# Paged grouped-query attention layer followed by a low-rank expert layer

A Trainium2 kernel in raw Bass, and a series of changes to it. Each change is traced through the code, then its result is given.

The kernel runs 4 head groups of 8 token tiles, each tile holding 4 batch rows and 8 row-head pairs. For a pair, the tensor engine forms scores in `SX`, the vector engine adds the mask and takes a minimum, the scalar engine exponentiates into `probs`, and the tensor engine transposes `probs` through `PT` and `pT` to weigh the values into `O`. The gpsimd engine gathers cached values into `v_rows` and computes the rotary sums, while the sync engine loads weights and pages and carries each tile's running sum between `y_dram` and `y_tile`. After the last group a second stage adds its own projection to `y_all` and stores the output. Counting semaphores order everything, several of them given an initial credit.

## The inputs

The reference program's inputs, by name, type and shape:

~~~text
x: float32 [32, 32, 512]
itok_Bx16_0_63: int32 [32, 16]
itok_B_207_1644: int32 [32]
itok_B_0_7: int32 [32]
L0_cond_Wq: float32 [4096, 512]
L0_cond_Wk: float32 [1024, 512]
L0_cond_Wv: float32 [1024, 512]
L0_cond_Wo: float32 [512, 4096]
L0_cond_q_norm_w: float32 [128]
L0_cond_k_norm_w: float32 [128]
L0_cond_k_cache: float32 [64, 32, 8, 128]
L0_cond_v_cache: float32 [64, 32, 8, 128]
L1_cond_W: float32 [512, 512]
L1_cond_Wr: float32 [8, 512]
L1_cond_A: float32 [8, 16, 512]
L1_cond_B: float32 [8, 512, 16]
~~~

## The kernel

This version passes the check below. Parts that the changes do not touch are left out, as marked.

~~~python
from contextlib import ExitStack
import concourse.bass as bass
from concourse import mybir
ALU = mybir.AluOpType
ACT = mybir.ActivationFunctionType
AX = mybir.AxisListType
F32 = mybir.dt.float32
F32R = mybir.dt.float32r
I32 = mybir.dt.int32
BF16 = mybir.dt.bfloat16
P = 128
BATCH, SEQ, HID = 32, 32, 512
D, HQ, HK = 128, 32, 8
PAGES, PSIZE, NPP = 64, 32, 16
L = NPP * PSIZE
REP = HQ // HK
GK = 2
GROUPS = HK // GK
TILES = BATCH * SEQ // P
ROWS = P // SEQ
PAIRS = ROWS * GK
KC = HID // P
LC = L // P
PPC = P // PSIZE
KEYS = L + SEQ
HALVES = 10
PARTS = GROUPS * HALVES + 4
UNITS = PAGES // 8
UNIT_PAGES = PAGES // UNITS
NBLK = 3
GQ = GK * REP
TOKENS_CACHED = PAGES * PSIZE
SCALE = 1.0 / float(D) ** 0.5
EPS = 1e-6
BIG = 1e30
E_, R_ = 8, 16
ER = E_ * R_
MAGIC = 12582912.0
TWO_PI_1, TWO_PI_2, TWO_PI_3 = 6.28125, 0.0019350051879882812, 3.019916050561733e-07
PI_LOW = 3.1415925
# ... lines 41 to 50 left out
def program(nc, xT, x, kv, wqkv, wo, block_table, seqlens, lang, qw, kw, inv_freq, w1T, aT, bT, out, y_dram):
    kT_dram = nc.dram_tensor("kT_pages", (GROUPS * PAGES, D, 2 * GK * PSIZE), F32, kind="Internal").ap()
    mask_dram = nc.dram_tensor("mask_rows", (BATCH, KEYS), BF16, kind="Internal").ap()
    ctx = ExitStack()
    with ctx:
        sb = lambda n, s, d=F32: ctx.enter_context(nc.sbuf_tensor(n, s, d))
        pb = lambda n, s: ctx.enter_context(nc.psum_tensor(n, s, F32))
        sem = lambda n: ctx.enter_context(nc.semaphore(n))
# ... lines 59 to 68 left out
        rope_v = sb("rope_v", [P, 512])
        squares = sb("squares", [P, 512], BF16)
        sumsq = sb("sumsq", [P, NBLK, REP])
        meansq = sb("meansq", [P, REP])
        rstd = sb("rstd", [P, REP])
        q_rot = sb("q_rot", [P, 512])
        k_rot = sb("k_rot", [P, GK * D])
        v_next = sb("v_next", [P, GK * D])
        v_new = sb("v_new", [P, GK * D])
        qT_hi = sb("qT_hi", [P, GK, ROWS, REP, SEQ], F32R)
        qT_lo = sb("qT_lo", [P, GK, ROWS, REP, SEQ], F32R)
        kT = sb("kT", [P, ROWS, NPP + 1, 2, GK, SEQ], F32R)
        v_rows = sb("v_rows", [P, ROWS, LC, GK * D])
        kn = sb("kn", [P, 2, GK * D])
        k_split = sb("k_split", [P, UNIT_PAGES, 2, GK, PSIZE], F32R)
        scores = sb("scores", [P, 2, KEYS])
        min_all = sb("min_all", [P, PAIRS])
        probs = sb("probs", [P, 2, L + P])
        den = sb("den", [P, PAIRS])
        rden = sb("rden", [P, PAIRS])
        pT = sb("pT", [P, L + P])
        oT_hi = sb("oT_hi", [P, GQ, P], F32R)
        oT_lo = sb("oT_lo", [P, GQ, P], F32R)
        mask = sb("mask", [P, ROWS, KEYS], BF16)
        y_tile = sb("y_tile", [P, HID])
        ident = sb("ident", [P, P])
        cos = sb("cos", [P, TILES, D // 2])
        sin = sb("sin", [P, TILES, D // 2])
        table = sb("table", [P, 4, D])
        norm_w = sb("norm_w", [P, 2, D])
        warm = sb("warm", [P, 1])
        minus_half = sb("minus_half", [P, REP])
        row_i = sb("row_i", [BATCH, 1], I32)
# ... lines 102 to 105 left out
        lang_t = sb("lang_t", [P, TILES])
        v_base = sb("v_base", [P, BATCH * LC])
        step_idx = sb("step_idx", [P, ROWS * LC], I32)
        pages = sb("pages", [1, BATCH * NPP], I32)
        expert = sb("expert", [P, E_])
        mask_w = sb("mask_w", [P, 2, D])
        SX = pb("SX", [P, 1536])
        PT = pb("PT", [P, 1024])
        O = pb("O", [P, 512])
        PROJ = pb("PROJ", [P, 512])
        MISC = pb("MISC", [P, 512])
        names = ("consts_in bt_in pages_in ident_ready iota_ready setup trig const_ready idx_ready scratch_free "
                 "stage0_in stage1_in w_hi_ready w_lo_ready xT_in x_hi_ready x_ready y_init y_in y_added y_stored "
                 "proj_done raw_ready sq_ready ms_ready pow_ready uv_ready sum_ready rot_ready table_ready "
                 "kT_new_done kT_new_hi_ready kT_new_ready q_turned qT_hi_ready qT_ready v_new_ready "
                 "kn0a_in kn0b_in kn_in ku_done ku_hi ku_ready ku_stored mask_made mask_stored mask0_in mask1_in "
                 "s_done min_ready exp_done rden_ready probs_ready "
                 "pT_done pT_ready pv_done o_hi_ready o_ready y_done "
                 "l1_turned l1_thi l1_tlo l1_h l1_hcopy l1_g l1_e l1_gh l1_ghT l1_ghThi l1_ghTlo "
                 "l1_base l1_sum l1_out trig_w step_idx_ready base_ready warm").split()
        sm = {n: sem(n) for n in names}
        v_in = [sem(f"v_in{b}") for b in range(ROWS)]
        kT_in = [sem(f"kT_in{b}") for b in range(ROWS)]
        l1_y_in = [sem(f"l1_y{b}_in") for b in range(ROWS)]
        freq = y_tile[:, 288:288 + D // 2]
        seq_i = y_tile.bitcast(I32)[:, 352:352 + BATCH]
        lang_i = y_tile.bitcast(I32)[:, 384:384 + BATCH]
        CREDIT = 1
        MIN_CREDIT = 2
        credits = [sm[n] for n in ("o_ready", "y_added", "exp_done", "y_done", "pv_done")]
        y_all = v_rows[:, :, :, :].rearrange("p b c n -> p (b c n)").rearrange("p (t n) -> p t n", t=TILES)
        h_all = probs[:, :, :].rearrange("p a n -> p (a n)")[:, 0:TILES * (ER + E_)].rearrange("p (t n) -> p t n", t=TILES)
        gh = scores[:, :, :].rearrange("p a n -> p (a n)")[:, 0:TILES * ER].rearrange("p (t n) -> p t n", t=TILES)
        pair_gt = rope_u[:, :].rearrange("p (t e f) -> p t e f", t=TILES, e=E_)
        pair_eq = rope_v[:, :].rearrange("p (t e f) -> p t e f", t=TILES, e=E_)
        lg = raw[:, 0:64].rearrange("p (t e) -> p t e", t=TILES)
        lower = raw[:, 64:128].rearrange("p (e f) -> p e f", e=E_)
        rank = raw[:, 128:192].rearrange("p (t e) -> p t e", t=TILES)
        gate = raw[:, 192:256].rearrange("p (t e) -> p t e", t=TILES)
        top = raw[:, 256:264]
        total = raw[:, 264:272]
        expo = raw[:, 272:336].rearrange("p (t e) -> p t e", t=TILES)
        y_rows = y_dram.rearrange("(t p) n -> t p n", p=P)
        v_half = kv.rearrange("n (z m) -> (n z) m", z=2)
        def three_pass(out_ps, lhs, rhs, n, first=0, stop_at=None):
            mm = None
            for c in range(first, first + n):
                (ah, al), (bh, bl) = lhs(c), rhs(c)
                for k, (a, b) in enumerate(((ah, bh), (ah, bl), (al, bh))):
                    mm = nc.tensor.matmul(out_ps, a, b, start=(c == 0 and k == 0), stop=(c == stop_at and k == 2))
            return mm
        bank = lambda k: SX[:, k * 512:(k + 1) * 512]
        wide = [bank(0), bank(1), bank(2), PT[:, 0:512], PT[:, 512:1024], O[:, :]]
        narrow = [PROJ, MISC]
        y_turned = lambda t: lambda c: (wo_hi[:, t, c * P:(c + 1) * P], wo_lo[:, t, c * P:(c + 1) * P])
        NP1 = NPP + 1
        SX_AT = (512 - 9 * SEQ, 1024 - 8 * SEQ)
        def parts_of_score(p):
            if p % 2 == 0:
                return (0, 9), (9, NP1)
            return (8, NP1), (0, 8)
        def new_rows(b):
            return slice(L - b * SEQ, L - b * SEQ + P)
        def unit_views(ps, dst):
            src = ps.rearrange("p (h q s) -> p h q s", h=GK, q=UNIT_PAGES)
            return src, [dst[:, :, z, :, :].rearrange("p q h s -> p h q s") for z in range(2)]
        first_units = kT[:, :, :, :, :, :].rearrange("p b j z h s -> p (b j) z h s")
        def unit_split(u, startup):
            return first_units[:, u * UNIT_PAGES:(u + 1) * UNIT_PAGES] if startup else k_split[:, :, :, :, :]
        HI_AT = ((6, 1), (6, 2), (6, 4), (6, 5), (6, 7), (7, 1), (0, 0), (0, 1), (0, 3), (0, 4))
        LO_AT = ((6, 2), (6, 3), (6, 5), (6, 6), (7, 0), (7, 2), (0, 1), (0, 2), (0, 4), (0, 5))
        L1_HI_AT = ((6, 1), (6, 2), (6, 3), (6, 6))
        L1_LO_AT = ((6, 2), (6, 3), (6, 4), (6, 7))
        WO_FIRST = 2 * NBLK
        def half_parts(m):
            if m < WO_FIRST:
                c = 2 * (m % 2)
                return tuple(w[:, m // 2, c:c + 2, :] for w in (w_hi, w_lo))
            c = 2 * (m - WO_FIRST)
            return tuple(w[:, c:c + 2, :] for w in (wo_hi, wo_lo))
        def l1_parts(m):
            if m < 2:
# ... lines 188 to 191 left out
        def l1_stage(m):
# ... lines 193 to 195 left out
            if m == 2:
                return flat[:, 0:KC * (ER + E_)].rearrange("p (c n) -> p c n", c=KC)
            return flat[:, 0:HID]
        BLOCK_AT = (1, 3, 5)
        L1_SUB = 10
        def unit_at(t, p):
            if not isinstance(t, int):
                return t + 1 if p == 1 else None
            if t == 0:
                return {2: 0, 3: 1}.get(p)
            return t + 1 if t < TILES - 1 and p == 1 else None
        def next_tile(g, t):
            return (g + 1, 0) if isinstance(t, int) and t == TILES - 1 else (g, t + 1)
        block = ctx.enter_context(nc.Block())
        @block.sync
        def _(sp):
            for s in credits:
                sp.sem_inc(s, CREDIT)
            sp.sem_inc(sm["min_ready"], MIN_CREDIT)
            sp.sem_inc(sm["y_stored"], 16)
            page = [sp.alloc_register(f"page{j}") for j in range(NPP)]
            def load_half(g, m):
                src = (wqkv[bass.ds(g * NBLK + m // 2, 1), :, :] if m < WO_FIRST
                       else wo[bass.ds(g * 2 + (m - WO_FIRST) // 2, 1), :, :])
                c = m % 2
                sp.dma_start(stage[:, c, :, :], src.rearrange("a p n -> p (a n)").rearrange("p (c n) -> p c n", c=KC)
                             [:, 2 * c:2 * c + 2, :]).then_inc(sm["stage1_in" if c else "stage0_in"], 16)
            def next_half(g, m):
                sp.wait_ge(sm["w_lo_ready"], g * HALVES + m - 1)
                sp.nop(nofuse=True)
                load_half(g, m)
# ... lines 227 to 240 left out
            def load_mask(i, t, half):
# ... lines 242 to 244 left out
                sp.dma_start(mask[:, 2 * half:2 * half + 2, :].rearrange("p b n -> p (b n)"),
                             rows.to_broadcast([P, 2 * KEYS])).then_inc(sm["mask1_in" if half else "mask0_in"], 16)
            def load_kn(n, g, u):
                sp.wait_ge(sm["ku_done"], n)
# ... lines 249 to 271 left out
            sp.wait_ge(sm["mask_made"], 1)
            sp.dma_start(mask_dram[:, :], y_tile.bitcast(BF16)[0:BATCH, 0:KEYS]).then_inc(sm["mask_stored"], 16)
            sp.wait_ge(sm["pages_in"], 16)
            sp.wait_ge(sm["ku_stored"], 16 * UNITS)
            for b in range(ROWS):
# ... lines 277 to 281 left out
                if b == 0:
                    sp.wait_ge(sm["mask_stored"], 16)
                    for half in range(2):
                        sp.dma_start(mask[:, 2 * half:2 * half + 2, :].rearrange("p b n -> p (b n)"),
                                     mask_dram[2 * half:2 * half + 2, :].rearrange("(a b) n -> a (b n)", a=1)
                                     .to_broadcast([P, 2 * KEYS])).then_inc(sm["mask1_in" if half else "mask0_in"], 16)
            next_half(0, 6)
            next_half(0, 7)
# ... lines 290 to 292 left out
            def body(g, t, final):
# ... lines 294 to 299 left out
                    load_kn(n_unit, g + 1, 0)
                if not final and fixed and t == TILES - 2:
                    next_half(g + 1, 0)
                    next_half(g + 1, 1)
                if final and fixed and t == TILES - 2:
                    for m in range(2):
                        sp.wait_ge(sm["w_lo_ready"], GROUPS * HALVES + m - 1)
                        sp.dma_start(stage[:, m, :, :], w1T.rearrange("p (c n) -> p c n", c=KC)[:, 2 * m:2 * m + 2, :]
                                     ).then_inc(sm["stage1_in" if m else "stage0_in"], 16)
                sp.wait_ge(sm["y_stored"], (i + 1) * 16)
                sp.nop(nofuse=True)
                sp.dma_start(y_tile[:, :], y_rows[bass.ds(t, 1), :, :].rearrange("a p n -> p (a n)")
                             ).then_inc(sm["y_in"], 16)
                if not last:
                    if fixed and t == TILES - 1:
                        sp.wait_ge(sm["ku_stored"], (g + 2) * 16 * UNITS)
                    load_pages(i + 1, gn, tn, 0)
                if not (final and fixed and t >= TILES - 2):
                    load_x(i + 2, (t + 2) % TILES if fixed else t + 2)
# ... lines 319 to 366 left out
                sp.dma_start(y_rows[bass.ds(t, 1), :, :].rearrange("a p n -> p (a n)"), y_tile[:, :]
                             ).then_inc(sm["y_stored"], 16)
            walk(sp, body)
            out_rows = out.rearrange("b s n -> (b s) n").rearrange("(t p) n -> t p n", p=P)
            for t in range(TILES):
                sp.wait_ge(sm["l1_sum"], t + 1)
                sp.dma_start(out_rows[t, :, :], y_all[:, t, :]).then_inc(sm["l1_out"], 16)
            sp.wait_ge(sm["l1_out"], 16 * TILES)
        @block.tensor
        def _(pe):
# ... lines 377 to 404 left out
            def q_of(b, h):
                return tuple(q[:, h, b, :, :].rearrange("p r s -> p (r s)") for q in (qT_hi, qT_lo))
            def score(i, p):
# ... lines 408 to 416 left out
                for k, (j0, j1) in enumerate(parts_of_score(p)):
                    pe.wait_ge(sm["min_ready"], n + 1 + k)
                    k_hi, k_lo = (kT[:, b, j0:j1, z, h, :] for z in range(2))
                    at = SX_AT[p % 2] + j0 * SEQ
                    mm = three_pass(SX[:, at:at + (j1 - j0) * SEQ], lambda c: (q_hi, q_lo), lambda c: (k_hi, k_lo), 1, 0, 0)
                mm.then_inc(sm["s_done"], 1)
            def turn_probs(i, p):
                b = p // GK
                pe.wait_ge(sm["probs_ready"], i * PAIRS + p + 1)
                for c in range(LC):
                    nc.tensor.transpose(PT[:, c * P:(c + 1) * P], probs[:, p % 2, c * P:(c + 1) * P], ident[:, :])
                nc.tensor.transpose(PT[:, L:L + P], probs[:, p % 2, new_rows(b)], ident[:, :]
                                    ).then_inc(sm["pT_done"], 1)
            def weigh(i, p):
                b, h = p // GK, p % GK
                pe.wait_ge(sm["pT_ready"], i * PAIRS + p + 1)
                pe.wait_ge(sm["o_ready"], CREDIT + i * PAIRS + p)
                if h == 0:
                    pe.wait_ge(v_in[b], (i + 1) * 16 * LC)
                if p == 0:
                    pe.wait_ge(sm["v_new_ready"], i + 1)
                for c in range(LC):
                    nc.tensor.matmul(O[:, 0:P], v_rows[:, b, c, h * D:(h + 1) * D], pT[:, c * P:(c + 1) * P],
                                     start=c == 0, stop=False)
                cols = slice(h * D, (h + 1) * D)
                rows = slice(b * SEQ, (b + 1) * SEQ)
                nc.tensor.matmul(O[:, 0:P], v_new[rows, cols], pT[rows, L:L + P], start=False, stop=True
                                 ).then_inc(sm["pv_done"], 1)
            def project_out(i, h, wcount):
# ... lines 446 to 470 left out
            def body(g, t, final):
                i = g * TILES + t
                fixed = isinstance(t, int)
                end_of_group = fixed and t == TILES - 1
                last = final and end_of_group
                wcount = g * HALVES + (HALVES if end_of_group else 0)
                fill = [[(0, c) for c in range(KC)], [(1, 0), (1, 1)], [(1, 2), (1, 3)],
                        [(2, 0), (2, 1)], [(2, 2), (2, 3)], [], []]
                for p in range(PAIRS - 1):
                    turn_probs(i, p)
                    if p + 2 < PAIRS:
                        score(i, p + 2)
                    for k, c in fill[p] if not last else []:
                        proj(i + 1, k, (c, 1), wcount)
                    u = unit_at(t, p)
                    if u is not None and not final:
                        n = UNITS + g * UNITS + u
                        pe.wait_ge(sm["kn_in"], (n + 1 - UNITS) * 16)
                        pe.wait_ge(sm["y_added"], CREDIT + i)
                        pe.wait_ge(sm["ku_ready"], n)
                        turn_unit(MISC, kn)
                    if not last and p == 4:
                        pe.wait_ge(sm["y_added"], CREDIT + i)
                        if not final:
                            if fixed:
                                pe.wait_ge(sm["ku_ready"], UNITS + g * UNITS + min(t + 2, UNITS))
                            else:
                                pe.wait_ge(sm["ku_ready"], UNITS + g * UNITS + t + 2)
                        turn_q(i + 1, 0)
                    if not last and p == 5:
                        pe.wait_ge(sm["qT_ready"], (i + 1) * GK + 1)
                        turn_k(i + 1)
                    weigh(i, p)
                    if not last and p == PAIRS - 2:
                        score(i + 1, 0)
                        pe.wait_ge(sm["raw_ready"], (i + 1) * NBLK + NBLK)
                        turn_q(i + 1, 1)
                turn_probs(i, PAIRS - 1)
                if not last:
                    pe.wait_ge(sm["kT_new_ready"], i + 2)
                project_out(i, 0, g * HALVES + WO_FIRST + 2)
                weigh(i, PAIRS - 1)
                if not last:
                    score(i + 1, 1)
                project_out(i, 1, g * HALVES + WO_FIRST + 2)
# ... lines 516 to 527 left out
            def dense(t):
                if t >= 6:
                    pe.wait_ge(sm["l1_sum"], t - 5)
                three_pass(wide[t % 6], y_turned(t), lambda c: (w_hi[:, 0, c, :], w_lo[:, 0, c, :]), KC)
            def turn_gh(t):
                pe.wait_ge(sm["l1_gh"], t + 1)
                if t >= 2:
                    pe.wait_ge(sm["l1_ghTlo"], t - 1)
                nc.tensor.transpose(narrow[t % 2][:, 0:P], gh[:, t, :], ident[:, :]).then_inc(sm["l1_ghT"], 1)
            def up(t):
                pe.wait_ge(sm["l1_ghTlo"], t + 1)
# ... lines 539 to 541 left out
                nc.tensor.matmul(wide[t % 6], ah, bl, start=False, stop=False)
                nc.tensor.matmul(wide[t % 6], al, bh, start=False, stop=True).then_inc(sm["l1_base"], 1)
            pe.wait_ge(sm["w_lo_ready"], PARTS)
            pe.wait_ge(sm["min_ready"], MIN_CREDIT + GROUPS * TILES * PAIRS)
# ... lines 546 to 571 left out
        def _(act):
# ... lines 573 to 589 left out
            def take_block(i, k):
# ... lines 591 to 593 left out
                if k == 0:
                    nc.scalar.activation(raw[:, 0:GK * D], PROJ[:, 0:GK * D], ACT.Copy)
                    act.wait_ge(sm["v_new_ready"], i)
                    nc.scalar.activation(v_next[:, :], PROJ[:, GK * D:512], ACT.Copy).then_inc(sm["raw_ready"], 1)
                else:
                    nc.scalar.activation(raw[:, :], PROJ[:, :], ACT.Copy).then_inc(sm["raw_ready"], 1)
# ... lines 600 to 607 left out
            def take_kT_new(i):
                act.wait_ge(sm["kT_new_done"], i + 1)
                act.wait_ge(sm["s_done"], i * PAIRS)
                nc.scalar.activation(kT[:, :, NPP, 0, :, :], MISC[:, 0:GK * P].rearrange("p (h b s) -> p b h s", h=GK, b=ROWS),
                                     ACT.Copy).then_inc(sm["kT_new_hi_ready"], 1)
            def take_qT(i, h):
                act.wait_ge(sm["q_turned"], i * GK + h + 1)
                src = PROJ if h else MISC
                nc.scalar.activation(qT_hi[:, h, :, :, :].rearrange("p b r s -> p r b s"),
                                     src[:, :].rearrange("p (r b s) -> p r b s", r=REP, b=ROWS), ACT.Copy
                                     ).then_inc(sm["qT_hi_ready"], 1)
            def take_unit(n, ps, dst, startup):
                act.wait_ge(sm["ku_done"], n + 1)
                if not startup:
                    act.wait_ge(sm["ku_stored"], n * 16)
                src, (hi, _) = unit_views(ps, dst)
                nc.scalar.activation(hi, src, ACT.Copy).then_inc(sm["ku_hi"], 1)
            def take_pT(i, p):
                act.wait_ge(sm["pT_done"], i * PAIRS + p + 1)
                nc.scalar.activation(pT[:, :], PT[:, 0:L + P], ACT.Copy).then_inc(sm["pT_ready"], 1)
            def exponent(i, p):
                act.wait_ge(sm["min_ready"], MIN_CREDIT + i * PAIRS + p + 1)
                nc.scalar.activation(probs[:, p % 2, 0:KEYS], scores[:, p % 2, :], ACT.Exp, bias=min_all[:, p:p + 1],
                                     scale=-1.0, accum_out=den[:, p:p + 1]).then_inc(sm["exp_done"], 1)
            def round_half(n, m, hi, src):
                act.wait_ge(sm["stage1_in" if m % 2 else "stage0_in"], (n // 2 + m // 2 + 1) * 16)
                nc.scalar.activation(hi, src, ACT.Copy).then_inc(sm["w_hi_ready"], 1)
            def round_weights(g, t, p, final):
                for m in range(HALVES):
                    own = m >= WO_FIRST
                    if (t, p) != HI_AT[m] or (final and not own):
                        continue
                    group = g if own else g + 1
                    if own:
                        act.wait_ge(sm["y_done"], CREDIT + g * TILES)
                    else:
# ... lines 644 to 649 left out
            def startup_halves(m):
                for m in (m, m + 1):
                    round_half(0, m, half_parts(m)[0], stage[:, m % 2, :, :])
            def startup_unit(u):
                take_unit(u, wide[u % 6], unit_split(u, True), True)
# ... lines 655 to 673 left out
            act.wait_ge(sm["setup"], 3)
            nc.scalar.activation(warm[:, :], minus_half[:, 0:1], ACT.Exp).then_inc(sm["warm"], 1)
            exponent(0, 0)
            exponent(0, 1)
            def body(g, t, final):
                i = g * TILES + t
                last = final and isinstance(t, int) and t == TILES - 1
                for p in range(PAIRS):
                    take_pT(i, p)
                    if not last and p == 5:
                        square_block(i + 1, 2)
                        take_kT_new(i + 1)
                    if p + 2 < PAIRS:
                        exponent(i, p + 2)
                    elif p == PAIRS - 2 and not last:
                        exponent(i + 1, 0)
                        take_qT(i + 1, 1)
                    elif not last:
                        exponent(i + 1, 1)
                    if not last and p == 0:
                        take_block(i + 1, 0)
                        square_block(i + 1, 0)
                    if not last and p == 2:
                        take_block(i + 1, 1)
                        square_block(i + 1, 1)
                    if not last and p == 4:
                        take_qT(i + 1, 0)
                        take_block(i + 1, 2)
                    u = unit_at(t, p)
                    if u is not None and not final:
                        take_unit(UNITS + g * UNITS + u, MISC[:, :], k_split, False)
                    if isinstance(t, int):
                        round_weights(g, t, p, final)
            walk(act, body)
            def take_h(t):
                act.wait_ge(sm["l1_h"], t + 1)
                nc.scalar.activation(h_all[:, t, :], narrow[t % 2][:, 0:ER + E_], ACT.Copy).then_inc(sm["l1_hcopy"], 1)
            for t in range(TILES):
                act.wait_ge(sm["l1_turned"], t + 1)
# ... lines 713 to 719 left out
            act.wait_ge(sm["l1_g"], L1_SUB)
            nc.scalar.activation(expo, lg, ACT.Exp).then_inc(sm["l1_e"], 1)
            for t in range(TILES):
                act.wait_ge(sm["l1_ghT"], t + 1)
                nc.scalar.activation(x_hi[:, t % 4, :], narrow[t % 2][:, 0:P], ACT.Copy).then_inc(sm["l1_ghThi"], 1)
        @block.vector
        def _(dve):
            V = nc.vector
            count = [0]
            def setup(ins):
                count[0] += 1
                ins.then_inc(sm["setup"], 1)
                dve.wait_ge(sm["setup"], count[0])
            def rest_half(n, m, lo, hi, src):
                dve.wait_ge(sm["w_hi_ready"], n + m + 1)
                dve.wait_ge(sm["w_lo_ready"], n + m)
                V.tensor_tensor(lo, src, hi.bitcast(F32), ALU.subtract).then_inc(sm["w_lo_ready"], 1)
# ... lines 737 to 747 left out
            def startup_halves(m):
                for m in (m, m + 1):
                    hi, lo = half_parts(m)
                    rest_half(0, m, lo, hi, stage[:, m % 2, :, :])
# ... lines 752 to 755 left out
            def split_x(i):
                dve.wait_ge(sm["xT_in"], (i + 1) * 16)
                dve.wait_ge(sm["proj_done"], i * NBLK)
                V.tensor_copy(x_hi[:, :, :], x_raw[:, :, :]).then_inc(sm["x_hi_ready"], 1)
                dve.wait_ge(sm["x_hi_ready"], i + 1)
                V.tensor_tensor(x_lo[:, :, :], x_raw[:, :, :], x_hi[:, :, :].bitcast(F32), ALU.subtract
                                ).then_inc(sm["x_ready"], 1)
            def rotate(i, k):
# ... lines 764 to 772 left out
                for f in range(2):
                    last = V.tensor_tensor(r4(rope_v)[:, :, f, :], r4(raw)[:, :, 1 - f, :],
                                           table[:, tc + 1:tc + 2, f * 64:(f + 1) * 64].to_broadcast([P, n, 64]), ALU.mult)
                last.then_inc(sm["uv_ready"], 1)
            def minimum(i, p):
# ... lines 778 to 782 left out
                if p % 4 == 0:
                    dve.wait_ge(sm["mask1_in" if p else "mask0_in"], (i + 1) * 16)
                dve.nop(nofuse=True)
                V.tensor_tensor_reduce(scores[:, p % 2, :], SX[:, SX_AT[p % 2]:SX_AT[p % 2] + KEYS], mask[:, b, :], 1.0, BIG,
                                       ALU.add, ALU.min, min_all[:, p:p + 1]).then_inc(sm["min_ready"], 1)
            def normalise(i, p):
                dve.wait_ge(sm["exp_done"], CREDIT + i * PAIRS + p + 1)
                V.reciprocal(rden[:, p:p + 1], den[:, p:p + 1]).then_inc(sm["rden_ready"], 1)
                dve.wait_ge(sm["rden_ready"], i * PAIRS + p + 1)
                V.tensor_scalar(probs[:, p % 2, 0:KEYS], probs[:, p % 2, 0:KEYS], rden[:, p:p + 1], None, ALU.mult
                                ).then_inc(sm["probs_ready"], 1)
            def take_o(i, p):
                b, h = p // GK, p % GK
                dve.wait_ge(sm["pv_done"], CREDIT + i * PAIRS + p + 1)
                src = O[:, 0:P].rearrange("p (r s) -> p r s", r=REP)
                hi = oT_hi[:, h * REP:(h + 1) * REP, b * SEQ:(b + 1) * SEQ]
                lo = oT_lo[:, h * REP:(h + 1) * REP, b * SEQ:(b + 1) * SEQ]
                V.tensor_copy(hi, src).then_inc(sm["o_hi_ready"], 1)
                dve.wait_ge(sm["o_hi_ready"], i * PAIRS + p + 1)
                V.tensor_tensor(lo, src, hi.bitcast(F32), ALU.subtract).then_inc(sm["o_ready"], 1)
            def rest_kT_new(i):
                dve.wait_ge(sm["kT_new_hi_ready"], i + 1)
                V.tensor_tensor(kT[:, :, NPP, 1, :, :], MISC[:, 0:GK * P].rearrange("p (h b s) -> p b h s", h=GK, b=ROWS),
                                kT[:, :, NPP, 0, :, :].bitcast(F32), ALU.subtract).then_inc(sm["kT_new_ready"], 1)
            def rest_qT(i, h):
                dve.wait_ge(sm["qT_hi_ready"], i * GK + h + 1)
                turned = lambda q: q[:, h, :, :, :].rearrange("p b r s -> p r b s")
                src = PROJ if h else MISC
                V.tensor_tensor(turned(qT_lo), src[:, :].rearrange("p (r b s) -> p r b s", r=REP, b=ROWS),
                                turned(qT_hi).bitcast(F32), ALU.subtract).then_inc(sm["qT_ready"], 1)
            def add_y(i, dst):
                dve.wait_ge(sm["y_done"], CREDIT + i + 1)
                dve.wait_ge(sm["y_in"], (i + 1) * 16)
                V.tensor_tensor(dst, y_tile[:, :], MISC[:, :], ALU.add).then_inc(sm["y_added"], 1)
            V.memset(probs[:, :, KEYS:L + P], 0.0)
            split_x(0)
            startup_halves(0)
            for u in range(4):
                rest_unit(u, wide[u % 6], unit_split(u, True))
            dve.wait_ge(sm["consts_in"], 96)
            dve.wait_ge(sm["iota_ready"], 3)
            setup(V.memset(minus_half[:, :], -0.5))
            setup(V.tensor_copy(row_f[:, :], row_i[:, :]))
            seq_f, lang_f = rope_v[:, 0:BATCH], rope_v[:, BATCH:2 * BATCH]
            setup(V.tensor_copy(seq_f, seq_i[:, :]))
            setup(V.tensor_copy(lang_f, lang_i[:, :]))
            per_row = lambda a, j: a[j * SEQ:(j + 1) * SEQ, :].rearrange("p (t j) -> p t j", j=ROWS)[:, :, j]
            for j in range(ROWS):
                q = slice(j * SEQ, (j + 1) * SEQ)
                setup(V.tensor_copy(pos[q, :], per_row(seq_f, j)))
                setup(V.tensor_copy(lang_t[q, :], per_row(lang_f, j)))
                setup(V.tensor_scalar(in_page[q, :], in_page[q, :], float(-j * SEQ), None, ALU.add))
            setup(V.tensor_scalar(pos[:, :], pos[:, :], in_page[:, 0:1], None, ALU.add))
            half_d = D // 2
            def angles(ts, parts=(0, 1)):
# ... lines 838 to 844 left out
                for part in parts:
# ... lines 846 to 853 left out
                    setup(V.tensor_scalar(d, d, add, PI_LOW, ALU.add, ALU.min))
                    V.tensor_scalar(d, d, -PI_LOW, None, ALU.max).then_inc(sm["trig"], 1)
            angles(slice(0, 1))
            for u in range(4, UNITS):
# ... lines 858 to 866 left out
            for j in range(PPC):
                q = slice(j * PSIZE, (j + 1) * PSIZE)
                V.tensor_scalar(v_base[q, :], pages_f[q, :].rearrange("p (a j) -> p a j", j=PPC)[:, :, j],
                                float(2 * PSIZE), in_row[q, 0:1], ALU.mult, ALU.add).then_inc(sm["idx_ready"], 1)
            dve.wait_ge(sm["trig"], 2)
            rotate(0, 0)
# ... lines 873 to 885 left out
            def body(g, t, final):
                i = g * TILES + t
                fixed = isinstance(t, int)
                last = final and fixed and t == TILES - 1
                for p in range(PAIRS - 2):
                    normalise(i, p + 1)
                    if not last and p in BLOCK_AT:
                        rotate(i + 1, BLOCK_AT.index(p))
                    minimum(i, p + 2)
                    if not last and p == 4:
                        rest_qT(i + 1, 0)
                    if not last and p == 5:
                        rest_kT_new(i + 1)
                    u = unit_at(t, p)
                    if u is not None and not final:
                        rest_unit(UNITS + g * UNITS + u, MISC[:, :], k_split)
                    take_o(i, p)
                    if fixed:
                        rest_weights(g, t, p, final)
                normalise(i, PAIRS - 1)
                take_o(i, PAIRS - 2)
                if not last:
                    minimum(i + 1, 0)
                if fixed:
                    rest_weights(g, t, PAIRS - 2, final)
                if not last:
                    rest_qT(i + 1, 1)
                    normalise(i + 1, 0)
                take_o(i, PAIRS - 1)
                if not last:
                    minimum(i + 1, 1)
                if not (final and fixed and t >= TILES - 2):
                    split_x(i + 2)
                if fixed:
                    rest_weights(g, t, PAIRS - 1, final)
                add_y(i, y_all[:, TILES - 1, :] if last else y_tile[:, :])
# ... lines 922 to 967 left out
            for t in range(TILES):
                dve.wait_ge(sm["l1_base"], t + 1)
                V.tensor_tensor(y_all[:, t, :], wide[t % 6], y_all[:, t, :], ALU.add).then_inc(sm["l1_sum"], 1)
                if t + 2 < TILES:
                    rest_ghT(t + 2)
        @block.gpsimd
        def _(pool):
            G = nc.gpsimd
            G.memset(ident[:, :], 0.0).then_inc(sm["ident_ready"], 1)
            pool.wait_ge(sm["ident_ready"], 1)
            G.affine_select(out=ident[:, :], in_=ident[:, :], compare_op=ALU.not_equal, fill=1.0, base=0,
# ... lines 979 to 985 left out
            def gather(b, first, n):
                for c in range(first, first + n):
                    G.indirect_dma_start(v_rows[:, b, c, :], None, v_half[:, :],
                                         bass.IndirectOffsetOnAxis(ap=step_idx[:, b * LC + c:b * LC + c + 1], axis=0)
                                         ).then_inc(v_in[b], 16)
            def take_indices(t, b0, b1, nth):
                pool.nop(nofuse=True)
                G.tensor_copy(step_idx[:, b0 * LC:b1 * LC], v_base[:, bass.ds(t * (ROWS * LC) + b0 * LC, (b1 - b0) * LC)]
                              ).then_inc(sm["step_idx_ready"], 1)
                pool.wait_ge(sm["step_idx_ready"], nth)
                pool.nop(nofuse=True)
            def make_table(i, tn):
                pool.wait_ge(sm["uv_ready"], i * NBLK)
                c, s = (a[:, bass.ds(tn, 1), :].rearrange("p a n -> p (a n)") for a in (cos, sin))
                for z, scale in ((0, -SCALE), (1, 1.0)):
                    for f, sign in ((0, -1.0), (1, 1.0)):
                        cols = slice(f * 64, (f + 1) * 64)
                        other = slice((1 - f) * 64, (2 - f) * 64)
                        G.tensor_tensor(table[:, 2 * z, cols], c, weights[z][:, cols], ALU.mult
                                        ).then_inc(sm["table_ready"], 1)
                        G.tensor_tensor(table[:, 2 * z + 1, cols], s, weights_signed[z][:, other], ALU.mult
                                        ).then_inc(sm["table_ready"], 1)
            weights = [norm_w[:, 0, :], norm_w[:, 1, :]]
            weights_signed = [mask_w[:, 0, :], mask_w[:, 1, :]]
            def make_rstd(i, k):
                n = GK if k == 0 else REP
                nth = i * NBLK + k + 1
                pool.wait_ge(sm["rot_ready"], nth - 1)
                pool.wait_ge(sm["sq_ready"], nth)
                pool.nop(nofuse=True)
                G.tensor_scalar(meansq[:, 0:n], sumsq[:, k, 0:n], 1.0 / D, EPS, ALU.mult, ALU.add
                                ).then_inc(sm["ms_ready"], 1)
                pool.wait_ge(sm["ms_ready"], nth)
                G.tensor_tensor(rstd[:, 0:n], meansq[:, 0:n], minus_half[:, 0:n], ALU.pow).then_inc(sm["pow_ready"], 1)
            def rotate_sum(i, k):
                n = GK if k == 0 else REP
                nth = i * NBLK + k + 1
                pool.wait_ge(sm["uv_ready"], nth)
                pool.nop(nofuse=True)
                w = n * D
                G.tensor_tensor(rope_u[:, 0:w], rope_u[:, 0:w], rope_v[:, 0:w], ALU.add).then_inc(sm["sum_ready"], 1)
                pool.wait_ge(sm["sum_ready"], nth)
                pool.wait_ge(sm["pow_ready"], nth)
                if k == 0:
                    pool.wait_ge(sm["kT_new_done"], i)
                    dst = k_rot[:, :]
                else:
                    pool.wait_ge(sm["q_turned"], i * GK + k - 1)
                    dst = q_rot[:, :]
                G.tensor_tensor(dst.rearrange("p (r d) -> p r d", d=D), rope_u[:, 0:w].rearrange("p (r d) -> p r d", d=D),
                                rstd[:, 0:n].rearrange("p (r a) -> p r a", a=1).to_broadcast([P, n, D]), ALU.mult
                                ).then_inc(sm["rot_ready"], 1)
            def keep_v(i):
                pool.wait_ge(sm["raw_ready"], i * NBLK + 1)
                pool.wait_ge(sm["pv_done"], CREDIT + i * PAIRS)
                pool.nop(nofuse=True)
                G.tensor_copy(v_new[:, :], v_next[:, :]).then_inc(sm["v_new_ready"], 1)
            def rest_half(m):
                hi, lo = half_parts(m)
                pool.wait_ge(sm["w_hi_ready"], m + 1)
                pool.wait_ge(sm["w_lo_ready"], m)
                G.tensor_tensor(lo, stage[:, m % 2, :, :], hi.bitcast(F32), ALU.subtract).then_inc(sm["w_lo_ready"], 1)
            pool.wait_ge(sm["consts_in"], 96)
            G.tensor_scalar(norm_w[:, 0, :], norm_w[:, 0, :], -SCALE, 0.0, ALU.mult, ALU.add).then_inc(sm["trig_w"], 1)
            pool.wait_ge(sm["trig_w"], 1)
            for z in range(2):
                G.tensor_scalar(mask_w[:, z, 0:64], norm_w[:, z, 0:64], 1.0, 0.0, ALU.mult, ALU.add).then_inc(sm["trig_w"], 1)
                G.tensor_scalar(mask_w[:, z, 64:128], norm_w[:, z, 64:128], -1.0, 0.0, ALU.mult, ALU.add).then_inc(sm["trig_w"], 1)
            pool.wait_ge(sm["trig_w"], 5)
            rest_half(2)
            rest_half(3)
# ... lines 1057 to 1061 left out
            pool.wait_ge(sm["ku_done"], UNITS)
            take_indices(0, 0, ROWS - 1, 1)
            gather(0, 0, LC)
            make_rstd(0, 1)
            rotate_sum(0, 1)
            gather(1, 0, LC)
            make_rstd(0, 2)
            rotate_sum(0, 2)
            gather(2, 0, LC)
            pool.wait_ge(sm["const_ready"], 4)
            def body(g, t, final):
                i = g * TILES + t
                fixed = isinstance(t, int)
                last = final and fixed and t == TILES - 1
                tn = 0 if fixed and t == TILES - 1 else t + 1
                keep_v(i)
                if not last:
                    make_table(i + 1, tn)
                b = ROWS - 1
                take_indices(t, b, b + 1, 2 * i + 2)
                gather(b, 0, LC)
                if last:
                    return
                if fixed and t == TILES - 1:
                    G.tensor_scalar(v_base[:, :], v_base[:, :], float(2 * TOKENS_CACHED), 0.0, ALU.add, ALU.add
                                    ).then_inc(sm["base_ready"], 1)
                    pool.wait_ge(sm["base_ready"], g + 1)
                for k in range(NBLK):
                    make_rstd(i + 1, k)
                    rotate_sum(i + 1, k)
                    if k == 0:
                        for row in range(ROWS - 1):
                            pool.wait_ge(v_in[row], (i + 1) * 16 * LC)
                        take_indices(tn, 0, ROWS - 1, 2 * i + 3)
                    pool.wait_ge(sm["pv_done"], CREDIT + i * PAIRS + k * GK + GK)
                    pool.nop(nofuse=True)
                    gather(k, 0, LC)
            walk(pool, body)
def kernel(x, itok_Bx16_0_63, itok_B_207_1644, itok_B_0_7, L0_cond_Wq, L0_cond_Wk, L0_cond_Wv, L0_cond_Wo,
# ... lines 1101 to 1104 left out
    def chunked(wT):
        return np.asarray(wT).reshape(KC, P, -1).transpose(1, 0, 2).reshape(P, -1)
# ... lines 1107 to 1132 left out
    for name, a in ins.items():
        a = np.ascontiguousarray(a)
        arrays[f"in_{name}"] = a
        args[name] = nc.dram_tensor(f"in_{name}", a.shape, mybir.dt.from_np(a.dtype), kind="ExternalInput").ap()
    out = nc.dram_tensor("out_0", (BATCH, SEQ, HID), F32, kind="ExternalOutput").ap()
    y_dram = nc.dram_tensor("y_running", (BATCH * SEQ, HID), F32, kind="Internal").ap()
# ... lines 1139 to 1142 left out
~~~

## The check

Each version is built for the chip and then run in the instruction-level simulator with its race detector on. The run must end, and the outputs must be finite and agree with the reference within bounds. A version can fail by a data race (a PSUM bank conflict among them), a semaphore race, a deadlock, NaN or inf, wrong values, a read of memory that it has not written, or a refusal by the build. The simulator fills memory that was never written with NaN and refuses most reads of bytes that still belong to an earlier tile.

## Change 1, to the kernel above

~~~diff
--- before.py
+++ after.py
@@ -814,7 +814,6 @@
                 dve.wait_ge(sm["y_done"], CREDIT + i + 1)
                 dve.wait_ge(sm["y_in"], (i + 1) * 16)
                 V.tensor_tensor(dst, y_tile[:, :], MISC[:, :], ALU.add).then_inc(sm["y_added"], 1)
-            V.memset(probs[:, :, KEYS:L + P], 0.0)
             split_x(0)
             startup_halves(0)
             for u in range(4):
@@ -1078,6 +1077,7 @@
                 if not last:
                     make_table(i + 1, tn)
                 b = ROWS - 1
+                pool.wait_ge(v_in[b], i * 16 * LC)
                 take_indices(t, b, b + 1, 2 * i + 2)
                 gather(b, 0, LC)
                 if last:
~~~

The change removes the memset of `probs[:, :, KEYS:L + P]` and adds a wait on `v_in[b]` in the gpsimd `body` before the last row's `take_indices`. Two things are to be checked: whether every column of `probs` that `turn_probs` reads through `new_rows(b)` has been written by then, and whether `v_in[b]` reaches `i * 16 * LC` from gathers issued before that wait.

`probs` is declared `[P, 2, L + P]`, so each half has 512 + 128 = 640 columns. `exponent` writes `probs[:, p % 2, 0:KEYS]` and `normalise` rescales the same range, where `KEYS` is 512 + 32 = 544. The removed memset was the writer of columns 544 to 639. For `b = 0`, `new_rows(b)` is columns 512 to 639, and `turn_probs` transposes all 128 of them. The last 96 still hold the simulator's NaN. Each source column becomes one output partition, so partitions 32 to 127 of `PT[:, L:L + P]` are NaN when `take_pT` copies `PT[:, 0:L + P]`.

Each pass of the gpsimd `body` issues `gather(b, 0, LC)` for row 3: four DMAs adding 16 each. Before pass `i` these total `i * 64`, which is the awaited `i * 16 * LC`, so the new wait ends.

On a chip the leftover bits would reach only partitions that `weigh` skips, since it reads `pT[rows, L:L + P]` with `rows` 0 to 31 here. The check still meets non-finite data.

Verdict: it produces NaN or inf.

Result: the version produced NaN or inf.

~~~text
NonfiniteError: PT has 12288 nan elements, 15%
~~~

## Change 2, to the kernel above

~~~diff
--- before.py
+++ after.py
@@ -212,7 +212,6 @@
             for s in credits:
                 sp.sem_inc(s, CREDIT)
             sp.sem_inc(sm["min_ready"], MIN_CREDIT)
-            sp.sem_inc(sm["y_stored"], 16)
             page = [sp.alloc_register(f"page{j}") for j in range(NPP)]
             def load_half(g, m):
                 src = (wqkv[bass.ds(g * NBLK + m // 2, 1), :, :] if m < WO_FIRST
@@ -306,7 +305,7 @@
                         sp.wait_ge(sm["w_lo_ready"], GROUPS * HALVES + m - 1)
                         sp.dma_start(stage[:, m, :, :], w1T.rearrange("p (c n) -> p c n", c=KC)[:, 2 * m:2 * m + 2, :]
                                      ).then_inc(sm["stage1_in" if m else "stage0_in"], 16)
-                sp.wait_ge(sm["y_stored"], (i + 1) * 16)
+                sp.wait_ge(sm["y_stored"], i * 16)
                 sp.nop(nofuse=True)
                 sp.dma_start(y_tile[:, :], y_rows[bass.ds(t, 1), :, :].rearrange("a p n -> p (a n)")
                              ).then_inc(sm["y_in"], 16)
~~~

The change removes the initial increment of 16 on `y_stored` and lowers by 16 the count awaited before the load of `y_tile`. Two things are to be checked: whether the new count still requires the preceding tile's store from `y_tile` to have landed, and whether the first load, now awaiting zero, is ordered after the startup uses of `y_tile` by other waits.

Each store out of `y_tile` at the end of the sync `body` carries `.then_inc(sm["y_stored"], 16)`. Ahead of the load for tile `i` stand the stores of tiles 0 to `i - 1`, which add `i * 16` from a start of zero. The wait asks for `i * 16`: 16 for tile 1, and 496 from 31 stores for tile 31. It therefore needs every increment issued so far, all 16 of the preceding store included. The DMA page of the Trainium skill says that only the full count means the data has landed, and no later store is in flight to fill a gap. The preceding store is complete before the load starts.

For `i = 0` the target is 0. The former target of 16 was met by `sp.sem_inc(sm["y_stored"], 16)` at the head of the sync engine's own stream, so it waited for no other engine's work. Before `body`, the sync engine still passes `mask_made` at 1, `mask_stored` at 16 for its own mask store out of `y_tile`, `ku_stored` at 128, and `w_lo_ready` at 5 and 6. Those waits, with the one on `trig` at 4 just before `body`, place the first load, and the diff touches none of them.

Verdict: it passes the check.

Result: the version passed the check.

## Change 3, to the kernel above

~~~diff
--- before.py
+++ after.py
@@ -212,7 +212,6 @@
             for s in credits:
                 sp.sem_inc(s, CREDIT)
             sp.sem_inc(sm["min_ready"], MIN_CREDIT)
-            sp.sem_inc(sm["y_stored"], 16)
             page = [sp.alloc_register(f"page{j}") for j in range(NPP)]
             def load_half(g, m):
                 src = (wqkv[bass.ds(g * NBLK + m // 2, 1), :, :] if m < WO_FIRST
~~~

The change removes the initial increment of 16 on `y_stored` and leaves the wait before the load of `y_tile` at `(i + 1) * 16`. Two things are to be checked: whether the `y_stored` increments issued before each such wait add up to the count it names, and whether each load of `y_tile` follows the preceding tile's store from it.

The sync engine's wait before the first load of `y_tile` is `sp.wait_ge(sm["y_stored"], (i + 1) * 16)`, which for `i = 0` names 16. The removed `sp.sem_inc(sm["y_stored"], 16)` supplied exactly that. The `credits` list holds `o_ready`, `y_added`, `exp_done`, `y_done` and `pv_done`, so its loop gives `y_stored` nothing. The next increment is carried by the store `sp.dma_start(y_rows[bass.ds(t, 1), :, :]...` at the end of the same `body`, on the same engine, after the wait. The count stands at 0 against 16.

The circle is short. The store of tile 0 follows the wait in the sync stream, and the wait needs that store's 16. The load behind the wait is never issued, so `y_in` stays below the 16 that `add_y(0, ...)` awaits, and the vector engine cannot produce the sum to be stored either.

As for load against store, wait `i` would name `(i + 1) * 16` when only `i` stores precede it, so it asks for tile `i`'s own later store. No load behind this wait is reached, and the other engines run dry behind the sync engine.

Verdict: it deadlocks.

Result: the version deadlocked.

~~~text
DeadlockException: Deadlock detected!
simulate(): machine quiescent with 8 timeline(s) still parked — deadlock:
  Core 0: SP waits for an instruction of its own.
  The program has branches, so an instruction said to be still to come may never run.
  Core 0: SP is stuck at I-593 (EventSemaphore, just before kernel.py:310): y_stored (Sem120) is 0 and must be >= 16. SP I-1274 (DMACopy, kernel.py:366) would add 16, but comes 173 instructions after this wait, on the same engine; 6 more instructions would add to it.
  Core 0: DVE is stuck at I-9448 (TensorTensor, kernel.py:754): ku_hi (Sem141) is 9 and must be >= 10. ACT I-8286 (Activation, kernel.py:623) adds 1 on each pass of its loop, and ACT is stuck in that loop at I-8299; 3 more instructions would add to it.
[cut]
~~~

## Change 4, on top of change 2

~~~diff
--- before.py
+++ after.py
@@ -83,7 +83,7 @@
         k_split = sb("k_split", [P, UNIT_PAGES, 2, GK, PSIZE], F32R)
         scores = sb("scores", [P, 2, KEYS])
         min_all = sb("min_all", [P, PAIRS])
-        probs = sb("probs", [P, 2, L + P])
+        probs = sb("probs", [P, 2, KEYS])
         den = sb("den", [P, PAIRS])
         rden = sb("rden", [P, PAIRS])
         pT = sb("pT", [P, L + P])
@@ -134,7 +134,7 @@
         MIN_CREDIT = 2
         credits = [sm[n] for n in ("o_ready", "y_added", "exp_done", "y_done", "pv_done")]
         y_all = v_rows[:, :, :, :].rearrange("p b c n -> p (b c n)").rearrange("p (t n) -> p t n", t=TILES)
-        h_all = probs[:, :, :].rearrange("p a n -> p (a n)")[:, 0:TILES * (ER + E_)].rearrange("p (t n) -> p t n", t=TILES)
+        h_all = probs[:, :, :].rearrange("p a n -> p (a n)").rearrange("p (t n) -> p t n", t=TILES)
         gh = scores[:, :, :].rearrange("p a n -> p (a n)")[:, 0:TILES * ER].rearrange("p (t n) -> p t n", t=TILES)
         pair_gt = rope_u[:, :].rearrange("p (t e f) -> p t e f", t=TILES, e=E_)
         pair_eq = rope_v[:, :].rearrange("p (t e f) -> p t e f", t=TILES, e=E_)
@@ -165,7 +165,7 @@
                 return (0, 9), (9, NP1)
             return (8, NP1), (0, 8)
         def new_rows(b):
-            return slice(L - b * SEQ, L - b * SEQ + P)
+            return slice(L - b * SEQ, KEYS)
         def unit_views(ps, dst):
             src = ps.rearrange("p (h q s) -> p h q s", h=GK, q=UNIT_PAGES)
             return src, [dst[:, :, z, :, :].rearrange("p q h s -> p h q s") for z in range(2)]
@@ -424,7 +424,7 @@
                 pe.wait_ge(sm["probs_ready"], i * PAIRS + p + 1)
                 for c in range(LC):
                     nc.tensor.transpose(PT[:, c * P:(c + 1) * P], probs[:, p % 2, c * P:(c + 1) * P], ident[:, :])
-                nc.tensor.transpose(PT[:, L:L + P], probs[:, p % 2, new_rows(b)], ident[:, :]
+                nc.tensor.transpose(PT[0:(b + 1) * SEQ, L:L + P], probs[:, p % 2, new_rows(b)], ident[:, :]
                                     ).then_inc(sm["pT_done"], 1)
             def weigh(i, p):
                 b, h = p // GK, p % GK
@@ -626,7 +626,7 @@
                 nc.scalar.activation(pT[:, :], PT[:, 0:L + P], ACT.Copy).then_inc(sm["pT_ready"], 1)
             def exponent(i, p):
                 act.wait_ge(sm["min_ready"], MIN_CREDIT + i * PAIRS + p + 1)
-                nc.scalar.activation(probs[:, p % 2, 0:KEYS], scores[:, p % 2, :], ACT.Exp, bias=min_all[:, p:p + 1],
+                nc.scalar.activation(probs[:, p % 2, :], scores[:, p % 2, :], ACT.Exp, bias=min_all[:, p:p + 1],
                                      scale=-1.0, accum_out=den[:, p:p + 1]).then_inc(sm["exp_done"], 1)
             def round_half(n, m, hi, src):
                 act.wait_ge(sm["stage1_in" if m % 2 else "stage0_in"], (n // 2 + m // 2 + 1) * 16)
@@ -788,7 +788,7 @@
                 dve.wait_ge(sm["exp_done"], CREDIT + i * PAIRS + p + 1)
                 V.reciprocal(rden[:, p:p + 1], den[:, p:p + 1]).then_inc(sm["rden_ready"], 1)
                 dve.wait_ge(sm["rden_ready"], i * PAIRS + p + 1)
-                V.tensor_scalar(probs[:, p % 2, 0:KEYS], probs[:, p % 2, 0:KEYS], rden[:, p:p + 1], None, ALU.mult
+                V.tensor_scalar(probs[:, p % 2, :], probs[:, p % 2, :], rden[:, p:p + 1], None, ALU.mult
                                 ).then_inc(sm["probs_ready"], 1)
             def take_o(i, p):
                 b, h = p // GK, p % GK
@@ -813,7 +813,6 @@
                 dve.wait_ge(sm["y_done"], CREDIT + i + 1)
                 dve.wait_ge(sm["y_in"], (i + 1) * 16)
                 V.tensor_tensor(dst, y_tile[:, :], MISC[:, :], ALU.add).then_inc(sm["y_added"], 1)
-            V.memset(probs[:, :, KEYS:L + P], 0.0)
             split_x(0)
             startup_halves(0)
             for u in range(4):
@@ -1077,6 +1076,7 @@
                 if not last:
                     make_table(i + 1, tn)
                 b = ROWS - 1
+                pool.wait_ge(v_in[b], i * 16 * LC)
                 take_indices(t, b, b + 1, 2 * i + 2)
                 gather(b, 0, LC)
                 if last:
~~~

The change cuts `probs` to `KEYS` columns, shortens the last transpose in `turn_probs` to match, drops the memset, and adds a `v_in[b]` wait on gpsimd. Two things are to be checked: whether every partition of `PT[:, L:L + P]` that `take_pT` copies has been written, and whether the rows of `pT` that `weigh` pairs with `v_new[rows, cols]` hold row `b`'s new keys.

With `KEYS` at 544, `slice(L - b * SEQ, KEYS)` is 32(b + 1) columns wide, matching the output `PT[0:(b + 1) * SEQ, L:L + P]`. For `b = 0` only partitions 0 to 31 are written, while `take_pT` copies all 128. `wide[4]` is `PT[:, 512:1024]`, and the 8 startup units go through `wide[u % 6]`. Unit 4 fills that bank on 128 partitions and 2 · 8 · 32 = 512 columns, as `unit_views` reads it. Later transposes overwrite it with probabilities, so the remaining partitions hold older finite values.

Source column `L - b * SEQ + j` lands on partition `j`. The new keys are columns 512 to 543, so they land on partitions 32b to 32b + 31, which is `rows` in `weigh`. The matmul reads `pT[rows, L:L + P]` alone and never touches older values.

No column past 543 remains for the memset to fill, and `h_all` needs 8 · 136 = 1088 = 2 · 544 elements. The `v_in[b]` wait asks for `i * 64`, which `i` earlier passes of four gathers at 16 supply.

Verdict: it passes the check.

Result: the version passed the check.
